# A change to a kernel

A Trainium2 kernel in raw Bass. Each change is traced through the code before it is run; then its result is given, and at the end why.

## The inputs

From the reference program:

~~~python
kernel_name = 'mk_gnn_preln_d2_gnn_r8_0fe3b5'
~~~

The reference program's inputs, by name, type and shape:

~~~text
x: float32 [6250, 64]
src: int32 [200000]
dst: int32 [200000]
edge_attr_64: float32 [200000, 64]
edge_weight: float32 [200000]
L0_gnn_W: float32 [64, 64]
L0_gnn_b: float32 [64]
L1_gnn_W_msg: float32 [128, 64]
L1_gnn_b_msg: float32 [64]
L1_gnn_W_upd: float32 [64, 64]
L1_gnn_b_upd: float32 [64]
L1_gnn_eps: float32 [1]
~~~

## The kernel

This version passes the check below. Parts that the changes do not touch are left out, as marked.

~~~python
import concourse.bass as bass
from concourse import mybir
from contextlib import ExitStack
def two_layer_gnn(
    nc: bass.Bass,
    x: bass.AP,
    src: bass.AP,
    dst: bass.AP,
    edge_attr: bass.AP,
    edge_weight: bass.AP,
    W0: bass.AP,
    b0: bass.AP,
    W_msg: bass.AP,
    b_msg: bass.AP,
    W_upd: bass.AP,
    b_upd: bass.AP,
    eps: bass.AP,
    out: bass.AP,
):
    fp32 = mybir.dt.float32
    i32 = mybir.dt.int32
    u16 = mybir.dt.uint16
# ... lines 23 to 25 left out
    ALU = mybir.AluOpType
    ACT = mybir.ActivationFunctionType
    AX = mybir.AxisListType
    N, D = x.shape
    E = src.shape[0]
    P = 128
    NB = -(-N // P)
    FULL = N // P
    TAIL = N - FULL * P
    KB = 7
    UNITS = NB // KB
    assert UNITS * KB == NB and FULL == NB - 1 and TAIL > 0
    KD = KB * D
    FIRST = UNITS // 2 + 1
    J = 8
    G = P * J
    SLOTS = 4
    NG = -(-E // G)
    NG = -(-NG // SLOTS) * SLOTS
    BODIES = NG // SLOTS
    LAST = NG - 1
    assert (NG - 1) * G < E <= NG * G
    TWICE = NG * G - E
    assert TWICE % J == 0
    WIN = 72
    MAXW = -(-N // WIN)
    DA = D + 1
    HALF = (P, NG - P)
    ROWS2 = (HALF[1] - 1) // 16 * 16
    LN_EPS = 1e-5
    DEG_EPS = 1e-6
    JG = J - 1
    EXTRA = ((1, 1), (1, 1))
    YS = 2
    TWOS = BODIES // 2
    assert BODIES % 2 == 1 and not EXTRA[0][YS // 2] == 0
    JP = [[JG - (s % 2 == 1 and EXTRA[layer][s // 2]) for s in range(SLOTS)] for layer in range(2)]
    JPY = [JP[0], [JP[0][s] - (s == YS) for s in range(SLOTS)]]
    GATHERED = [TWOS * (JPY[0][s] + JPY[1][s]) + JPY[0][s] for s in range(SLOTS)]
    SPLIT = 3
    PAIRS = NG // 2
    PE2 = 2 * P
    PE3 = 3 * P
    h0_table = nc.dram_tensor("h0_table", (N, D), fp32, kind="Internal").ap()
    p1_table = nc.dram_tensor("p1_table", (N, D), fp32, kind="Internal").ap()
    last_src = nc.dram_tensor("last_src", (2, KB, NG, P), i16, kind="Internal").ap()
    QB = (KB + 1) // 2
    BANK = 512
    assert QB * P == BANK and KB * DA <= BANK
    CONSTS = 7
    ctx = ExitStack()
    with ctx:
        def sb(name, shape, dt=fp32):
            return ctx.enter_context(nc.sbuf_tensor(name, shape, dt))
        def sem(name):
            return ctx.enter_context(nc.semaphore(name))
# ... lines 82 to 91 left out
        scale1 = sb("scale1", [P, 1])
# ... lines 93 to 100 left out
        def prep(flat, n):
            return flat[:, n * 2 * G:(n + 1) * 2 * G].rearrange("p (h e) -> p h e", h=2)
# ... lines 103 to 106 left out
        src_raw, dst_raw = prep(flat_i, 0), prep(flat_i, 1)
        src_f, dst_f, w_raw = prep(flat_f, 2), prep(flat_f, 3), prep(flat_f, 4)
# ... lines 109 to 111 left out
        stat = sb("stat", [P, 2, 4])
        stat_i = sb("stat_i", [P, 2, 1], i32)
        once = 10 * G + 2 * P + 2 * KB * P
        row_f = flat_f[0:1, once:once + 3 * NG].rearrange("a (q g) -> a q g", q=3)
        minus_row = flat_f[0:1, once + 3 * NG:once + 4 * NG]
        base_bc = flat_f[:, once + 4 * NG:once + 5 * NG]
        row_i = sb("row_i", [1, NG, 4], i32)
        x_sb = sb("x_sb", [P, NB, D])
        h_sb = sb("h_sb", [P, NB, D])
        sq = sb("sq", [P, 2, KB, D])
        ln_m = sb("ln_m", [P, 4, NB])
        ln_eps = sb("ln_eps", [P, 1])
        deg = sb("deg", [P, 2, KB])
        sums_sb = sb("sums_sb", [P, N + WIN])
        idx = sb("idx", [P, SLOTS, J], i32)
        rows = sb("rows", [P, SLOTS, J, DA])
        ea = sb("ea", [P, SLOTS, J * D])
        eT = sb("eT", [P, J // 2 * P])
        room = sb("room", [P, 4 * J * D])
        pre = room[:, 0:2 * J * D].rearrange("p (i e) -> p i e", i=2)
        msg = room[:, 2 * J * D:].rearrange("p (i e) -> p i e", i=2)
        hT = room[:, 0:2 * BANK].rearrange("p (i q e) -> p i q e", i=2, q=QB)
        dw = sb("dw", [P, SLOTS, 2, J])
        onehot = sb("onehot", [P, 2, J, WIN])
        spare = h_sb[:, :, :].rearrange("p n d -> p (n d)")
# ... lines 137 to 147 left out
        ps = ctx.enter_context(nc.psum_tensor("ps", [P, 8, 512], fp32))
# ... lines 149 to 152 left out
        psU = [ps[:, 1 + i, 0:KB * DA] for i in range(2)]
# ... lines 154 to 163 left out
        s_dst = sem("dst_loaded")
# ... lines 165 to 171 left out
        s_dstf = sem("dst_is_float")
# ... lines 173 to 176 left out
        s_stat_t = sem("group_stats_transposed")
        s_rowf = sem("base_row_ready")
        s_base_ps = sem("base_broadcast")
        s_tables = sem("edge_tables_ready")
        s_ln = sem("layer_norm_step")
        s_sub = [sem("centred0"), sem("centred1")]
        s_sq = [sem("squared0"), sem("squared1")]
        s_var = [sem("variance0_ready"), sem("variance1_ready")]
        s_std = [sem("std0_ready"), sem("std1_ready")]
        s_h = [sem("h0_ready"), sem("h1_ready")]
        s_tabw = [sem(f"table{n}_written") for n in range(2)]
        s_agg = sem("sums0_multiplied")
        s_x1 = sem("x1_ready")
        s_ht = sem("h1_transposed")
        s_htc = sem("h1_T_copied")
        s_seed = sem("sums_seeded")
        s_scale = sem("scale_ready")
        s_cleared = sem("weight_sums_cleared")
        s_last = sem("last_sources_ready")
        s_lastw = sem("last_sources_written")
        s_bc = [[sem(f"src_broadcast{n}_{i}") for i in range(2)] for n in range(2)]
        s_pick = [sem("pick0_ready"), sem("pick1_ready")]
        s_picked = [sem("picked0"), sem("picked1")]
        s_prow = [sem("picked_rows0_ready"), sem("picked_rows1_ready")]
        s_xpicked = [sem("extra0_picked"), sem("extra1_picked")]
# ... lines 202 to 237 left out
        def width(layer, i):
            return PE3 if EXTRA[layer][i] else PE2
        def extras(layer, b, i):
            return b * sum(EXTRA[layer]) + sum(EXTRA[layer][0:i + 1])
        def unit(t, u):
            return t[:, u * KB:(u + 1) * KB, :]
        def nodes(u):
            return sums_sb[0:D, u * KB * P:(u + 1) * KB * P].rearrange("f (n p) -> f n p", p=P)
        def block_nodes(n):
            return sums_sb[:, n * P:(n + 1) * P]
        @block.sync
        def _(sp):
# ... lines 250 to 253 left out
            sp.sem_inc(s_done, SLOTS)
            def blocks(table, lo, hi):
                return table[lo * P:hi * P, :].rearrange("(n p) d -> p n d", p=P)
            def load_edges(to, a, loaded):
                sp.dma_start(to[:, 0, :], a[0:P * G].rearrange("(r e) -> r e", e=G)).then_inc(loaded, 16)
                sp.dma_start(to[0:ROWS2, 1, :],
                             a[P * G:(P + ROWS2) * G].rearrange("(r e) -> r e", e=G)).then_inc(loaded, 16)
                sp.dma_start(to[ROWS2:HALF[1] - 1, 1, :],
                             a[(P + ROWS2) * G:LAST * G].rearrange("(r e) -> r e", e=G)).then_inc(loaded, 16)
                sp.dma_start(to[HALF[1] - 1:HALF[1], 1, :],
                             a[E - G:E].rearrange("(r e) -> r e", e=G)).then_inc(loaded, 16)
            def load_x(u):
                if u < UNITS - 1:
                    sp.dma_start(unit(x_sb, u), blocks(x, u * KB, (u + 1) * KB)).then_inc(s_x[u], 16)
                else:
                    sp.dma_start(x_sb[:, u * KB:FULL, :], blocks(x, u * KB, FULL)).then_inc(s_x[u], 16)
                    sp.dma_start(x_sb[0:TAIL, FULL, :], x[FULL * P:N, :]).then_inc(s_x[u], 16)
            for u in range(UNITS - 1):
                load_x(u)
# ... lines 273 to 277 left out
            def store(table, u, done):
                if u < UNITS - 1:
                    sp.dma_start(blocks(table, u * KB, (u + 1) * KB), unit(h_sb, u)).then_inc(done, 16)
                else:
                    sp.dma_start(blocks(table, u * KB, FULL), h_sb[:, u * KB:FULL, :]).then_inc(done, 16)
                    sp.dma_start(table[FULL * P:N, :], h_sb[0:TAIL, FULL, :]).then_inc(done, 16)
            def load_bc(layer, q, i):
                v = last_src[1].rearrange("k g e -> k (g e)")[:, bass.ds(q * PE2, PE2)].rearrange(
                    "(a k) n -> a k n", a=1)
                sp.dma_start(src_bc[:, i, :, 0:PE2], v.to_broadcast([P, KB, PE2])).then_inc(s_bc[layer][i], 16)
                if EXTRA[layer][i]:
                    v = last_src[0].rearrange("k g e -> k (g e)")[:, bass.ds(q * PE2 + P, P)].rearrange(
                        "(a k) n -> a k n", a=1)
                    sp.dma_start(src_bc[:, i, :, PE2:PE3], v.to_broadcast([P, KB, P])).then_inc(s_bc[layer][i], 16)
            for u in range(UNITS):
                sp.wait_ge(s_h[0], u + 1)
                store(h0_table, u, s_tabw[0])
            sp.wait_ge(s_last, 1)
            for t in range(2):
                sp.dma_start(last_src[t, :, 0:P, :].rearrange("k g e -> g k e"),
                             src_last[:, 0, t, :, :]).then_inc(s_lastw, 16)
                sp.dma_start(last_src[t, :, P:NG, :].rearrange("k g e -> g k e"),
                             src_last[0:HALF[1], 1, t, :, :]).then_inc(s_lastw, 16)
            sp.wait_ge(s_lastw, 64)
            for i in range(2):
                load_bc(0, i, i)
            sp.wait_ge(s_const, CONSTS)
            sp.dma_start(W0_sb[0:D, 0:D], W0).then_inc(s_w, 16)
            sp.dma_start(W0_sb[D:DA, 0:D], b0.rearrange("(a n) -> a n", a=1)).then_inc(s_w, 16)
            sp.dma_start(bm_bc[:, :], b_msg.rearrange("(a n) -> a n", a=1).to_broadcast([P, D])).then_inc(s_w, 16)
            for h in range(2):
                sp.dma_start(W1a_sb[h * D:(h + 1) * D, h * D:(h + 1) * D], W_msg[0:D, :]).then_inc(s_w, 16)
                sp.dma_start(W1b_sb[h * D:(h + 1) * D, h * D:(h + 1) * D], W_msg[D:2 * D, :]).then_inc(s_w, 16)
            for h in range(2):
                sp.dma_start(Wu_sb[h * D:(h + 1) * D, :], W_upd).then_inc(s_w, 16)
            sp.dma_start(bu_bc[:, :], b_upd.rearrange("(a n) -> a n", a=1).to_broadcast([P, D])).then_inc(s_w, 16)
            sp.dma_start(eps_sb[:, :], eps.rearrange("(a n) -> a n", a=1).to_broadcast([P, 1])).then_inc(s_w, 16)
            def load_ea(g, s):
                at = E - G if isinstance(g, int) and g == LAST else g * G
                v = edge_attr[bass.ds(at, G), :].rearrange("(p j) d -> p (j d)", j=J)
                sp.dma_start(ea[:, s, :], v).then_inc(s_ea[s], 16)
            for s in range(SLOTS):
                load_ea(s, s)
            def next_bc(layer, b, s):
                sp.wait_ge(s_pick[layer], 2 * b + (s // 2 + 2))
                load_bc(layer, 2 * b + (s // 2 + 3), (s // 2 + 1) % 2)
            def load_y(c):
                v = last_src[0].rearrange("k g e -> k (g e)")[:, bass.ds((c * (2 * SLOTS) + (SLOTS + YS)) * P, P)]
                sp.dma_start(src_y[:, :, 0:P], v.rearrange("(a k) n -> a k n", a=1).to_broadcast([P, KB, P])
                             ).then_inc(s_bcy, 16)
# ... lines 328 to 373 left out
        def _(pool):
            nc.gpsimd.memset(ident[:, :], 0.0).then_inc(s_identf, 1)
            pool.wait_ge(s_identf, 1)
            nc.gpsimd.affine_select(out=ident[:, :], in_=ident[:, :], compare_op=ALU.not_equal, fill=1.0,
                                    base=0, pattern=[[-1, P]], channel_multiplier=1).then_inc(s_const, 1)
            nc.gpsimd.iota(iota_i[:, :], pattern=[[1, WIN]], base=0, channel_multiplier=0).then_inc(s_const, 1)
            nc.gpsimd.memset(rows[:, :, :, D:DA], 1.0).then_inc(s_const, 1)
            nc.gpsimd.iota(node_i[:, :], pattern=[[KB * P, UNITS]], base=0,
                           channel_multiplier=1).then_inc(s_const, 1)
            pool.wait_ge(s_src, 64)
            nc.gpsimd.tensor_copy(src_f[:, 0, :], src_raw[:, 0, :])
            nc.gpsimd.tensor_copy(src_f[0:HALF[1], 1, :], src_raw[0:HALF[1], 1, :]).then_inc(s_srcf, 1)
            nc.gpsimd.memset(sums_sb[:, :], 0.0).then_inc(s_zero, 1)
            for layer, table in ((0, h0_table), (1, p1_table)):
                if layer == 1:
                    pool.wait_ge(s_agg, UNITS)
                    nc.gpsimd.memset(sums_sb[D:DA, :], 0.0).then_inc(s_cleared, 1)
                pool.wait_ge(s_tabw[layer], (UNITS + 1) * 16)
                def gathers(turn, tiles):
                    for s in range(SLOTS):
                        pool.wait_ge(s_const, CONSTS)
                        pool.wait_ge(s_idx[s], turn)
                        pool.wait_ge(s_used[s], turn)
                        if s == 0:
                            pool.sem_inc(s_passed, 1)
                        for j in range(tiles[s]):
                            nc.gpsimd.indirect_dma_start(
                                out=rows[:, s, j, 0:D], out_offset=None, in_=table[:, :],
                                in_offset=bass.IndirectOffsetOnAxis(ap=idx[:, s, j:j + 1].bitcast(u32), axis=0),
                            ).then_inc(s_gat[s], 16)
# ... lines 404 to 413 left out
        def _(act):
            def copy_dw(layer, g, slot):
                if layer == 0:
                    nc.scalar.copy(dw[:, slot, 1, :].unsqueeze(2), w_tab[:, :, bass.ds(g, 1)])
                nc.scalar.copy(dw[:, slot, 0, :].unsqueeze(2), dst_tab[:, :, bass.ds(g, 1)]).then_inc(s_dw[layer], 1)
            def copy_idx(g, s):
                nc.scalar.copy(idx[:, s, :].unsqueeze(2), src_tab[:, :, bass.ds(g, 1)]).then_inc(s_idx[s], 1)
            def square(layer, u):
                act.wait_ge(s_sub[layer], u + 1)
                if u >= 2:
                    act.wait_ge(s_var[layer], u - 1)
                nc.scalar.activation(sq[:, u % 2, :, :], unit(h_sb, u), ACT.Square).then_inc(s_sq[layer], 1)
            def root(layer, u):
                at = slice(u * KB, (u + 1) * KB)
                act.wait_ge(s_var[layer], u + 1)
                nc.scalar.activation(ln_m[:, 2, at], ln_m[:, 1, at], ACT.Sqrt, bias=ln_eps[:, 0:1],
                                     scale=1.0 / D).then_inc(s_std[layer], 1)
            def high(layer, u):
                nc.scalar.copy(unit(parts, u)[:, :, 0:D], unit(h_sb, u)).then_inc(s_hi[layer], 1)
            def middle(layer, u):
                act.wait_ge(s_rest[layer], u + 1)
                nc.scalar.copy(unit(parts, u)[:, :, D:2 * D], sq[:, u % 2, :, :]).then_inc(s_mid[layer], 1)
            def take(first, to, done):
                for half in range(2):
                    r = HALF[half]
                    act.wait_ge(s_tr, first + half + 1)
                    for m in range(2):
                        last = nc.scalar.copy(
                            to[:, 4 * m:4 * m + 4, half * P:half * P + r],
                            psR[half][:, m, :].rearrange("p (j g) -> p j g", g=P)[:, :, 0:r])
                    last.then_inc(done, 1)
            for u in range(UNITS + 1):
                if u < UNITS:
                    square(0, u)
                if u:
                    root(0, u - 1)
            take(0, src_tab, s_srct)
            act.wait_ge(s_srct, 2)
            for s in range(SLOTS):
                copy_idx(s, s)
            act.wait_ge(s_dst, 64)
            nc.scalar.copy(dst_f[:, 0, :], dst_raw[:, 0, :])
            nc.scalar.copy(dst_f[0:HALF[1], 1, :], dst_raw[0:HALF[1], 1, :]).then_inc(s_dstf, 1)
            for half in range(2):
                r = HALF[half]
                v = src_f[0:r, half, :].rearrange("r (p j) -> r j p", j=J)[:, JG - 1:J, :]
                for k in range(KB):
                    last = nc.scalar.activation(src_last[0:r, half, :, k, :], v, ACT.Copy, bias=-float(k * P))
            last.then_inc(s_last, 1)
            act.wait_ge(s_h[0], UNITS)
            for u in range(UNITS):
                high(0, u)
            take(2, dst_tab, s_dwt)
            for u in range(UNITS):
                middle(0, u)
# ... lines 469 to 473 left out
            def hot(layer, b, s):
                act.wait_ge(s_dw[layer], b * SLOTS + (s + 1))
                act.wait_ge(s_done, b * SLOTS + (layer * NG + s + 1))
                for j in range(J):
                    last = nc.scalar.activation(hots[s][:, j, :], iota[:, :], ACT.Abs, scale=-1.0,
                                                bias=dw[:, s, 0, j:j + 1])
                last.then_inc(s_dist[layer], 1)
                act.wait_ge(s_dist[layer], b * SLOTS + (s + 1))
                nc.scalar.activation(hots[s], hots[s], ACT.Relu, scale=-1.0,
                                     bias=1.0).then_inc(s_oh[layer], 1)
# ... lines 484 to 486 left out
            def first(c, odd, last_body):
                b = c * 2 + odd
                for s in range(SLOTS):
                    g = b * SLOTS + s
                    hot(0, b, s)
                    act.wait_ge(s_gat[s], c * (16 * (JPY[0][s] + JPY[1][s])) + 16 * (JPY[0][s] + odd * JPY[1][s]))
                    if last_body:
                        copy_idx(s, s)
                    else:
                        copy_idx((b + 1) * SLOTS + s, s)
                    act.wait_ge(s_dw[0], g + 1)
                    act.wait_ge(s_prow[0], g + 2)
                    if s % 2 and EXTRA[0][s // 2]:
                        act.wait_ge(s_xrow[0], extras(0, b, s // 2))
                    if odd and s == YS:
                        act.wait_ge(s_yrow, c + 2)
                    for j in range(J):
                        last = nc.scalar.activation(wrows[s][:, j, :], rows[:, s, j, :], ACT.Copy,
                                                    scale=dw[:, s, 1, j:j + 1])
                    last.then_inc(s_used[s], 1)
                    act.wait_ge(s_done, g + 3)
                    if last_body and s >= 2:
                        copy_dw(1, s - 2, s - 2)
                    else:
                        copy_dw(0, g + 2, (s + 2) % SLOTS)
            with act.Fori(0, TWOS) as c:
                for odd in range(2):
                    first(c, odd, False)
            first(TWOS, 0, True)
            act.wait_ge(s_scale, 1)
            def copy_hT(v):
                act.wait_ge(s_ht, v + 1)
                if v >= 2:
                    act.wait_ge(s_tab, v - 1)
                    act.wait_ge(s_seed, v - 1)
                nc.scalar.copy(hT[:, v % 2, 0:QB - 1, :], psH[v % 2][:, 0:QB - 1, :])
                nc.scalar.copy(hT[0:D, v % 2, QB - 1, :], psH[v % 2][0:D, QB - 1, :]).then_inc(s_htc, 1)
            def seed(v):
                act.wait_ge(s_htc, v + 1)
                nc.scalar.activation(nodes(v)[:, 0:KB:2, :], hT[0:D, v % 2, :, :], ACT.Copy,
                                     scale=scale1[0:D, 0:1])
                nc.scalar.activation(nodes(v)[:, 1:KB:2, :], hT[D:P, v % 2, 0:QB - 1, :], ACT.Copy,
                                     scale=scale1[D:P, 0:1]).then_inc(s_seed, 1)
            def high_of(u):
                act.wait_ge(s_tabc, u + 1)
                high(1, u)
            act.wait_ge(s_picked[0], NG)
            for u in range(UNITS):
                if u >= 3:
                    copy_hT(u - 3)
                if u >= UNITS - 2:
                    high_of(u - (UNITS - 2))
                square(1, u)
                if u:
                    root(1, u - 1)
                if u >= 3:
                    seed(u - 3)
            copy_hT(UNITS - 3)
            root(1, UNITS - 1)
            copy_hT(UNITS - 2)
            seed(UNITS - 3)
            copy_hT(UNITS - 1)
            middle(1, 0)
            middle(1, 1)
            high_of(2)
            high_of(3)
            seed(UNITS - 2)
            for u in range(2, UNITS):
                middle(1, u)
                if u + 2 < UNITS:
                    high_of(u + 2)
            seed(UNITS - 1)
            def message(b, s):
                act.wait_ge(s_et, b * SLOTS + (s + 1))
                nc.scalar.copy(eT[:, :], psT[:, :]).then_inc(s_etc, 1)
                hot(1, b, s)
                act.wait_ge(s_used[s], b + (1 + BODIES + 1))
                nc.scalar.activation(msgs[s], pre[:, s % 2, :], ACT.Gelu_apprx_tanh).then_inc(s_msg, 1)
            act.wait_ge(s_tabw[1], (UNITS + 1) * 16)
            act.wait_ge(s_parts[1], UNITS)
            with act.Fori(0, BODIES - 1) as b:
                for s in range(SLOTS):
                    message(b, s)
                    act.wait_ge(s_done, b * SLOTS + (NG + s + 3))
# ... lines 571 to 577 left out
            for u in range(UNITS):
                act.wait_ge(s_fin_b, u + 1)
                nc.scalar.activation(unit(h_sb, u), unit(h_sb, u), ACT.Gelu_apprx_tanh).then_inc(s_fin_g, 1)
        @block.tensor
        def _(pe):
            pe.wait_ge(s_const, CONSTS)
            def turn(a, half, to):
                r = HALF[half]
                v = a[0:r, half, :].rearrange("r (p j) -> r j p", j=J)
                for j in range(J):
                    last = nc.tensor.transpose(to[:, j // 4, (j % 4) * P:(j % 4) * P + r],
                                               v[:, j, :], ident[0:r, 0:r])
                last.then_inc(s_tr, 1)
# ... lines 591 to 599 left out
            last.then_inc(s_stat_t, 1)
            pe.wait_ge(s_dstf, 1)
            pe.wait_ge(s_srct, 1)
            turn(dst_f, 0, psR[0])
# ... lines 604 to 625 left out
            def extra(layer, i, half):
                for n in range(half * NB // 2, (half + 1) * NB // 2):
                    last = nc.tensor.matmul(psX, pick[layer][i][:, n, PE2:PE3], parts[:, n, :],
                                            start=(n == 0), stop=(n == NB - 1))
                return last
            def next_gathers(layer, b, s):
                i = (s + 1) // 2 % 2
                if s % 2:
                    gather(layer, b, s, 1)
                    if EXTRA[layer][i]:
                        pe.wait_ge(s_xrow[layer], extras(layer, b + (s + 1) // SLOTS, i) - 1)
                        extra(layer, i, 0)
                else:
                    if EXTRA[layer][i]:
                        extra(layer, i, 1).then_inc(s_xpicked[layer], 1)
                    gather(layer, b, s, 1)
            def gather_y(c):
                pe.wait_ge(s_ypick, c + 1)
                pe.wait_ge(s_yrow, c + 1)
                for n in range(NB):
                    last = nc.tensor.matmul(psY, pick_y[:, n, :], parts[:, n, :], start=(n == 0), stop=(n == NB - 1))
                last.then_inc(s_ypicked, 1)
            def product(layer, s, lhs, width, sets, done):
                for j in range(J):
                    at = j % sets * width
                    last = nc.tensor.matmul(psW[s % 2][at:at + width, :], lhs(j), hots[s][:, j, :],
                                            start=(j < sets), stop=(j >= J - sets))
                last.then_inc(done[layer], 1)
            def window(layer, b, s, lhs, width, sets):
                pe.wait_ge(s_oh[layer], b * SLOTS + (s + 1))
                pe.wait_ge(s_acc[layer], b * SLOTS + (s + 1))
                product(layer, s, lhs, width, sets, s_win)
            def more_flags(b):
                return pe.value_load(row_i[0:1, bass.ds(b * SLOTS, 1), 3], min_val=0, max_val=2 ** SLOTS - 1)
            def more_windows(layer, b, s, lhs, width, sets, more):
                g = b * SLOTS + s
                with pe.If((more & (1 << s)) > 0):
                    count = pe.value_load(row_i[0:1, bass.ds(g, 1), 1], min_val=1, max_val=MAXW)
                    before = pe.value_load(row_i[0:1, bass.ds(g, 1), 2], min_val=0, max_val=MAXW * NG)
                    with pe.Fori(0, count - 1) as i:
                        pe.wait_ge(s_more_oh[layer], before + i + 1)
                        product(layer, s, lhs, width, sets, s_more_win)
            idle = ident[:, :].bitcast(bf16)
            def busy(n):
                for _ in range(n):
                    nc.tensor.matmul(psG[0], idle[:, 0:P], idle[:, 0:SPLIT * D], start=True, stop=True)
# ... lines 672 to 676 left out
            def first(c, odd, last_body):
                b = c * 2 + odd
                for s in range(SLOTS):
                    if not (last_body and s == SLOTS - 1):
                        next_gathers(0, b, s)
                    if odd and s == YS - 2:
                        gather_y(c)
                    if s == 0:
                        more = more_flags(b)
                    if s % 2:
                        for r in (s - 1, s):
                            if last_body and r == SLOTS - 1:
                                pe.wait_ge(s_prow[0], NG)
                                busy(52)
                            pe.wait_ge(s_used[r], b + 2)
                            window(0, b, r, lambda j, r=r: wrows[r][:, j, :], DA, 1)
                        for r in (s - 1, s):
                            more_windows(0, b, r, lambda j, r=r: wrows[r][:, j, :], DA, 1, more)
# ... lines 695 to 701 left out
            def sums_product(u, rows_of, W, width, to):
                for k in range(KB):
                    last = nc.tensor.matmul(to[:, k * width:(k + 1) * width], block_nodes(u * KB + k)[0:rows_of, :], W,
                                            start=True, stop=True)
                return last
            for u in range(UNITS + 4):
                if u < UNITS:
                    if u >= 2:
                        pe.wait_ge(s_x1, u - 1)
                    sums_product(u, DA, W0_sb[:, :], DA, psU[u % 2]).then_inc(s_agg, 1)
                if u <= UNITS:
                    busy(16)
                if 3 <= u < UNITS + 3:
                    v = u - 3
                    pe.wait_ge(s_h[1], v + 1)
                    if v >= 2:
                        pe.wait_ge(s_htc, v - 1)
                    for q in range(QB):
                        w = min(2, KB - 2 * q) * D
# ... lines 721 to 724 left out
                if u >= 4:
                    v = u - 4
                    pe.wait_ge(s_htc, v + 1)
                    if v >= 2:
                        pe.wait_ge(s_tabc, v - 1)
# ... lines 730 to 734 left out
            def edge_transpose(b, s, shift):
                slot = (s + shift) % SLOTS
                g = b * SLOTS + (s + shift)
                pe.wait_ge(s_ea[slot], (b + (s + shift) // SLOTS + 1) * 16)
                if shift:
                    pe.wait_ge(s_etc, g)
                for q in range(J // 2):
                    last = nc.tensor.transpose(psT[:, q * P:(q + 1) * P], ea[:, slot, q * P:(q + 1) * P],
                                               ident[:, :])
                last.then_inc(s_et, 1)
            def edge_product(b, s, shift):
                g = b * SLOTS + (s + shift)
                pe.wait_ge(s_etc, g + 1)
                if shift:
                    pe.wait_ge(s_used[s], b + (1 + BODIES + 1))
                for q in range(J // 2):
                    last = nc.tensor.matmul(psM[:, q * P:(q + 1) * P], eT[:, q * P:(q + 1) * P],
                                            W1b_sb[:, :], start=True, stop=True)
                last.then_inc(s_em, 1)
# ... lines 754 to 789 left out
        def _(dve):
            at = [0, 0]
            def meta(ins):
                at[0] += 1
                ins.then_inc(s_dvm, 1)
                dve.wait_ge(s_dvm, at[0])
            def step(ins):
                at[1] += 1
                ins.then_inc(s_ln, 1)
                dve.wait_ge(s_ln, at[1])
# ... lines 800 to 806 left out
            def m(q, u):
                return ln_m[:, q, u * KB:(u + 1) * KB]
            def mb(q, u):
                return m(q, u).unsqueeze(2).to_broadcast([P, KB, D])
            def centre(layer, u):
                step(nc.vector.tensor_reduce(m(0, u), unit(x_sb, u), AX.X, ALU.add))
                nc.vector.scalar_tensor_tensor(out=unit(h_sb, u), in0=mb(0, u), scalar=-1.0 / D,
                                               in1=unit(x_sb, u), op0=ALU.mult,
                                               op1=ALU.add).then_inc(s_sub[layer], 1)
            def variance(layer, u):
                dve.wait_ge(s_sq[layer], u + 1)
                nc.vector.tensor_reduce(m(1, u), sq[:, u % 2, :, :], AX.X, ALU.add).then_inc(s_var[layer], 1)
            def normed(layer, u):
                dve.wait_ge(s_std[layer], u + 1)
                step(nc.vector.reciprocal(m(3, u), m(2, u)))
                nc.vector.scalar_tensor_tensor(out=unit(h_sb, u), in0=unit(h_sb, u), scalar=0.0,
                                               in1=mb(3, u), op0=ALU.max, op1=ALU.mult).then_inc(s_h[layer], 1)
            def rest(layer, u):
                dve.wait_ge(s_hi[layer], u + 1)
                if u >= 2:
                    dve.wait_ge(s_parts[layer], u - 1)
                nc.vector.tensor_tensor(sq[:, u % 2, :, :], unit(h_sb, u), unit(parts, u)[:, :, 0:D],
                                        ALU.subtract).then_inc(s_rest[layer], 1)
            def low(layer, u):
                dve.wait_ge(s_mid[layer], u + 1)
                nc.vector.tensor_tensor(unit(parts, u)[:, :, 2 * D:3 * D], sq[:, u % 2, :, :],
                                        unit(parts, u)[:, :, D:2 * D], ALU.subtract).then_inc(s_parts[layer], 1)
            for u in range(UNITS + 2):
                if u < UNITS:
                    dve.wait_ge(s_x[u], 32 if u == UNITS - 1 else 16)
                    centre(0, u)
                if u >= 2:
# ... lines 839 to 844 left out
            meta(nc.vector.memset(minus_row[:, :], -1.0))
            dve.wait_ge(s_dstf, 1)
            for half in range(2):
                r = HALF[half]
# ... lines 849 to 863 left out
            nc.vector.tensor_tensor_scan(row_f[:, 2, :], row_f[:, 1, :], minus_row[:, :], 0.0,
                                         ALU.add, ALU.add).then_inc(s_rowf, 1)
            dve.wait_ge(s_rowf, 1)
            meta(nc.vector.scalar_tensor_tensor(out=row_f[:, 2, :], in0=row_f[:, 2, :], scalar=1.0,
# ... lines 868 to 883 left out
            def onehots(layer, slot, done):
                nc.vector.tensor_tensor(hots[slot], iota[:, :].unsqueeze(1).to_broadcast([P, J, WIN]),
                                        dw[:, slot, 0, :].unsqueeze(2).to_broadcast([P, J, WIN]),
                                        ALU.is_equal).then_inc(done, 1)
            def sources(layer, i, turn):
                dve.wait_ge(s_bc[layer][i], turn * (32 if width(layer, i) == PE3 else 16))
            def pick_half(layer, i, half):
                w = width(layer, i)
                for c in range(0, FIRST) if half == 0 else range(FIRST, UNITS):
                    last = nc.vector.tensor_scalar(pick[layer][i][:, c * KB:(c + 1) * KB, :], src_bc[:, i, :, 0:w],
                                                   node_f[:, c:c + 1], None, ALU.is_equal)
                if half == 1:
                    last.then_inc(s_pick[layer], 1)
                return last
            def next_pick(layer, b, s):
                if s % 2:
                    dve.wait_ge(s_picked[layer], b * SLOTS + (s + 1))
                    dve.wait_ge(s_pick[layer], 2 * b + (s + 3) // 2)
                    sources(layer, (s + 3) // 2 % 2, b + ((s + 3) // 4 + 1))
                    pick_half(layer, (s + 3) // 2 % 2, 0)
                else:
                    pick_half(layer, (s // 2 + 1) % 2, 1)
            def second_pick(layer):
                dve.wait_ge(s_pick[layer], 1)
                sources(layer, 1, 1)
                pick_half(layer, 1, 0)
            def picked_rows(layer, b, s, shift):
                slot = (s + shift) % SLOTS
                dve.wait_ge(s_picked[layer], b * SLOTS + (s + shift + 1))
                nc.vector.tensor_reduce(rows[:, slot, JG, 0:D], psG[slot % 2].rearrange("p (q d) -> p d q", q=SPLIT),
                                        AX.X, ALU.add).then_inc(s_prow[layer], 1)
            def extra_rows(layer, b, s):
                dve.wait_ge(s_xpicked[layer], extras(layer, b, s // 2))
                nc.vector.tensor_reduce(rows[:, s + 1, JG - 1, 0:D], psX.rearrange("p (q d) -> p d q", q=SPLIT),
                                        AX.X, ALU.add).then_inc(s_xrow[layer], 1)
            def pick_y_part(c, lo, hi):
                if lo == 0:
                    dve.wait_ge(s_bcy, c * 16 + 16)
                for k in range(lo, hi):
                    last = nc.vector.tensor_scalar(pick_y[:, k * KB:(k + 1) * KB, :], src_y[:, :, 0:P],
                                                   node_f[:, k:k + 1], None, ALU.is_equal)
                if hi == UNITS:
                    last.then_inc(s_ypick, 1)
            def y_rows(c):
                dve.wait_ge(s_ypicked, c + 1)
                nc.vector.tensor_reduce(rows[:, YS, JG - 1, 0:D], psY.rearrange("p (q d) -> p d q", q=SPLIT),
                                        AX.X, ALU.add).then_inc(s_yrow, 1)
            def more_flags(b):
                return dve.value_load(row_i[0:1, bass.ds(b * SLOTS, 1), 3], min_val=0, max_val=2 ** SLOTS - 1)
            def base_of(b, s):
                return dve.value_load(row_i[0:1, bass.ds(b * SLOTS + s, 1), 0], min_val=0, max_val=N - 1)
            def sums(layer, b, s, width, base, more):
# ... lines 936 to 939 left out
                to = sums_sb[0:width, bass.ds(base, WIN)]
                nc.vector.tensor_tensor(to, to, psW[par][0:width, :], ALU.add).then_inc(s_acc[layer], 1)
                with dve.If((more & (1 << s)) > 0):
                    count = dve.value_load(row_i[0:1, bass.ds(g, 1), 1], min_val=1, max_val=MAXW)
# ... lines 944 to 946 left out
                    with dve.Fori(0, count - 1) as i:
                        k = before + i + 1
                        nc.vector.tensor_scalar_add(dw[:, s, 0, :], dw[:, s, 0, :],
                                                    -float(WIN)).then_inc(s_more_dw[layer], 1)
                        dve.wait_ge(s_more_dw[layer], k)
                        onehots(layer, s, s_more_oh[layer])
# ... lines 953 to 955 left out
                        to = sums_sb[0:width, bass.ds(at_node, WIN)]
                        nc.vector.tensor_tensor(to, to, psW[par][0:width, :], ALU.add).then_inc(s_more_acc[layer], 1)
                        dve.wait_ge(s_more_acc[layer], k)
                nc.vector.memset(tick[:, s:s + 1], 0.0).then_inc(s_done, 1)
# ... lines 960 to 970 left out
            def first(c, odd, last_body):
                b = c * 2 + odd
                for s in range(SLOTS):
                    if not last_body or s == 0:
                        next_pick(0, b, s)
                    if s == 0:
                        more = more_flags(b)
                    if last_body and s == 0:
                        nc.vector.memset(x_sb[:, FULL, :], 0.0).then_inc(s_pad, 1)
                    if s % 2 == 0:
                        base0 = base_of(b, s)
                    else:
                        base1 = base_of(b, s)
                    if last_body and s == 2:
                        pick_half(1, 0, 1)
                    if not (last_body and s == SLOTS - 1):
                        if s % 2 == 0 and EXTRA[0][s // 2]:
                            extra_rows(0, b, s)
                        picked_rows(0, b, s, 1)
                    if odd and s == YS - 1:
                        y_rows(c)
                    if not odd and not last_body and s % 2:
                        pick_y_part(c, s // 2 * (UNITS // 2), UNITS // 2 if s == 1 else UNITS)
                    if last_body and s == 1:
                        dve.wait_ge(s_picked[0], NG - 2)
                        dve.wait_ge(s_pick[0], PAIRS)
                        sources(1, 0, 1)
                        pick_half(1, 0, 0)
                    if s % 2:
                        sums(0, b, s - 1, DA, base0, more)
                        sums(0, b, s, DA, base1, more)
            with dve.Fori(0, TWOS) as c:
                for odd in range(2):
                    first(c, odd, False)
            first(TWOS, 0, True)
            def residual(u):
                dve.wait_ge(s_agg, u + 1)
                dve.wait_ge(s_x[u], 64 if u == UNITS - 1 else 32)
                agg = psU[u % 2].rearrange("p (n f) -> p n f", f=DA)
                step(nc.vector.tensor_scalar_add(deg[:, 0, :], agg[:, :, D], DEG_EPS))
                step(nc.vector.reciprocal(deg[:, 1, :], deg[:, 0, :]))
                step(nc.vector.tensor_tensor(unit(h_sb, u), agg[:, :, 0:D],
                                             deg[:, 1, :].unsqueeze(2).to_broadcast([P, KB, D]), ALU.mult))
                nc.vector.scalar_tensor_tensor(out=unit(x_sb, u), in0=unit(h_sb, u), scalar=0.0, in1=unit(x_sb, u),
                                               op0=ALU.max, op1=ALU.add).then_inc(s_x1, 1)
                dve.wait_ge(s_x1, u + 1)
            def table_rows(u):
                dve.wait_ge(s_tab, u + 1)
                nc.vector.tensor_tensor(unit(h_sb, u), psP[u % 2].rearrange("p (n d) -> p n d", d=D),
                                        bm_bc[:, :].unsqueeze(1).to_broadcast([P, KB, D]), ALU.add).then_inc(s_tabc, 1)
            dve.wait_ge(s_w, 16 * 11)
            nc.vector.tensor_scalar_add(scale1[:, :], eps_sb[:, :], 1.0).then_inc(s_scale, 1)
            dve.wait_ge(s_scale, 1)
            for u in range(UNITS + 4):
                if u < UNITS:
                    residual(u)
                    centre(1, u)
                if 2 <= u < UNITS + 2:
                    normed(1, u - 2)
                if 1 <= u <= UNITS:
                    variance(1, u - 1)
                if u >= 4:
                    table_rows(u - 4)
                if u == UNITS + 1:
                    rest(1, 0)
                    rest(1, 1)
                if u == UNITS + 2:
                    low(1, 0)
            low(1, 1)
            rest(1, 2)
            for u in range(2, UNITS):
                if u + 1 < UNITS:
                    rest(1, u + 1)
                low(1, u)
            dve.wait_ge(s_seed, UNITS)
            dve.wait_ge(s_cleared, 1)
            dve.wait_ge(s_picked[0], NG)
            second_pick(1)
            def message_sum(b, s, shift):
                slot = (s + shift) % SLOTS
                g = b * SLOTS + (s + shift)
                dve.wait_ge(s_em, g + 1)
                dve.wait_ge(s_gat[slot], 16 * GATHERED[slot]
                            + (b + (s + shift) // SLOTS + 1) * (16 * JP[1][slot]))
                dve.wait_ge(s_prow[1], g + 2)
                if slot % 2 and EXTRA[1][slot // 2]:
                    dve.wait_ge(s_xrow[1], extras(1, b, slot // 2))
                dve.wait_ge(s_msg, g + 1)
                nc.vector.tensor_tensor(pre[:, slot % 2, :].rearrange("p (j d) -> p j d", d=D),
                                        psM.rearrange("p (j d) -> p j d", d=D), rows[:, slot, :, 0:D],
                                        ALU.add).then_inc(s_used[slot], 1)
            picked_rows(1, 0, 0, 0)
            message_sum(0, 0, 0)
# ... lines 1064 to 1084 left out
            for u in range(UNITS + 1):
                if u < UNITS:
                    dve.wait_ge(s_fin_mm, u + 1)
                    nc.vector.tensor_tensor(unit(h_sb, u), psN[u % 2].rearrange("p (n d) -> p n d", d=D),
                                            bu_bc[:, :].unsqueeze(1).to_broadcast([P, KB, D]),
                                            ALU.add).then_inc(s_fin_b, 1)
                if u:
                    dve.wait_ge(s_fin_g, u)
                    nc.vector.tensor_tensor(unit(h_sb, u - 1), unit(h_sb, u - 1), unit(x_sb, u - 1),
                                            ALU.add).then_inc(s_fin, 1)
_INS = ["x", "src", "dst", "edge_attr_64", "edge_weight", "L0_gnn_W", "L0_gnn_b", "L1_gnn_W_msg",
        "L1_gnn_b_msg", "L1_gnn_W_upd", "L1_gnn_b_upd", "L1_gnn_eps"]
_OUTS = [((6250, 64), "float32")]
def kernel(**inputs):
# ... lines 1099 to 1104 left out
    for name in _INS:
        a = _np.ascontiguousarray(inputs[name])
        arrays[f"in_{name}_dram"] = a
        args.append(nc.dram_tensor(f"in_{name}_dram", a.shape, _mybir.dt.from_np(a.dtype), kind="ExternalInput").ap())
    for i, (shape, dtype) in enumerate(_OUTS):
        dt = _mybir.dt.from_np(_np.dtype(dtype))
        args.append(nc.dram_tensor(f"out_{i}_dram", shape, dt, kind="ExternalOutput").ap())
# ... lines 1112 to 1116 left out
~~~

## The check

Each version is built for the chip and then run in the instruction-level simulator with its race detector on. The run must end, and the outputs must be finite and agree with the reference within bounds. A version can fail by a data race, a semaphore race, a deadlock, NaN or inf, wrong values, a read of memory that it has not written, or a refusal by the build. The simulator fills memory that was never written with NaN and refuses most reads of bytes that still belong to an earlier tile. The race detector takes semaphore waits and drains, with what follows from them, as order. Queue order serves between TensorE's matmuls and transposes, except in the row-tile case below; on another engine it does not order a compute instruction's write after an earlier compute instruction's read, whatever the distance. It also counts as data races, when nothing orders them, two engines on one PSUM bank and 32-partition quadrant, reads included; two matmuls from different row tiles of one tiling mode into one bank and quadrant; and two Pool instructions in which different Q7 cores both read or both write the same 16 partitions, the cores being counted from each operand's start partition. A wait on an engine's compute instruction covers its earlier compute instructions. Most reads of SBUF or PSUM bytes last written under another tensor's name are refused, padding included.

## Change 1, to the kernel above

~~~diff
--- before.py
+++ after.py
@@ -121,7 +121,7 @@
         sq = sb("sq", [P, 2, KB, D])
         ln_m = sb("ln_m", [P, 4, NB])
         ln_eps = sb("ln_eps", [P, 1])
-        deg = sb("deg", [P, 2, KB])
+        deg = sb("deg", [P, 2, 2, KB])
         sums_sb = sb("sums_sb", [P, N + WIN])
         idx = sb("idx", [P, SLOTS, J], i32)
         rows = sb("rows", [P, SLOTS, J, DA])
@@ -186,6 +186,8 @@
         s_h = [sem("h0_ready"), sem("h1_ready")]
         s_tabw = [sem(f"table{n}_written") for n in range(2)]
         s_agg = sem("sums0_multiplied")
+        s_deg = sem("weight_sum_inverted")
+        s_mean = sem("sums0_scaled")
         s_x1 = sem("x1_ready")
         s_ht = sem("h1_transposed")
         s_htc = sem("h1_T_copied")
@@ -384,10 +386,20 @@
             nc.gpsimd.tensor_copy(src_f[:, 0, :], src_raw[:, 0, :])
             nc.gpsimd.tensor_copy(src_f[0:HALF[1], 1, :], src_raw[0:HALF[1], 1, :]).then_inc(s_srcf, 1)
             nc.gpsimd.memset(sums_sb[:, :], 0.0).then_inc(s_zero, 1)
+            pool.wait_ge(s_dst, 64)
+            nc.gpsimd.tensor_copy(dst_f[:, 0, :], dst_raw[:, 0, :])
+            nc.gpsimd.tensor_copy(dst_f[0:HALF[1], 1, :], dst_raw[0:HALF[1], 1, :]).then_inc(s_dstf, 1)
             for layer, table in ((0, h0_table), (1, p1_table)):
                 if layer == 1:
-                    pool.wait_ge(s_agg, UNITS)
-                    nc.gpsimd.memset(sums_sb[D:DA, :], 0.0).then_inc(s_cleared, 1)
+                    for v in range(UNITS):
+                        pool.wait_ge(s_agg, v + 1)
+                        hi = (v + 1) * KB * P if v < UNITS - 1 else N + WIN
+                        nc.gpsimd.memset(sums_sb[D:DA, v * KB * P:hi], 0.0).then_inc(s_cleared, 1)
+                        pool.wait_ge(s_htc, v + 1)
+                        nc.gpsimd.tensor_scalar(nodes(v)[:, 0:KB:2, :], hT[0:D, v % 2, :, :], scale1[0:D, 0:1], None,
+                                                ALU.mult)
+                        nc.gpsimd.tensor_scalar(nodes(v)[:, 1:KB:2, :], hT[D:P, v % 2, 0:QB - 1, :], scale1[D:P, 0:1],
+                                                None, ALU.mult).then_inc(s_seed, 1)
                 pool.wait_ge(s_tabw[layer], (UNITS + 1) * 16)
                 def gathers(turn, tiles):
                     for s in range(SLOTS):
@@ -451,9 +463,6 @@
             act.wait_ge(s_srct, 2)
             for s in range(SLOTS):
                 copy_idx(s, s)
-            act.wait_ge(s_dst, 64)
-            nc.scalar.copy(dst_f[:, 0, :], dst_raw[:, 0, :])
-            nc.scalar.copy(dst_f[0:HALF[1], 1, :], dst_raw[0:HALF[1], 1, :]).then_inc(s_dstf, 1)
             for half in range(2):
                 r = HALF[half]
                 v = src_f[0:r, half, :].rearrange("r (p j) -> r j p", j=J)[:, JG - 1:J, :]
@@ -521,41 +530,41 @@
                     act.wait_ge(s_seed, v - 1)
                 nc.scalar.copy(hT[:, v % 2, 0:QB - 1, :], psH[v % 2][:, 0:QB - 1, :])
                 nc.scalar.copy(hT[0:D, v % 2, QB - 1, :], psH[v % 2][0:D, QB - 1, :]).then_inc(s_htc, 1)
-            def seed(v):
-                act.wait_ge(s_htc, v + 1)
-                nc.scalar.activation(nodes(v)[:, 0:KB:2, :], hT[0:D, v % 2, :, :], ACT.Copy,
-                                     scale=scale1[0:D, 0:1])
-                nc.scalar.activation(nodes(v)[:, 1:KB:2, :], hT[D:P, v % 2, 0:QB - 1, :], ACT.Copy,
-                                     scale=scale1[D:P, 0:1]).then_inc(s_seed, 1)
+            def mean(u):
+                act.wait_ge(s_deg, u + 1)
+                agg = psU[u % 2].rearrange("p (n f) -> p n f", f=DA)
+                for k in range(KB):
+                    last = nc.scalar.activation(h_sb[:, u * KB + k, :], agg[:, k, 0:D], ACT.Relu,
+                                                scale=deg[:, u % 2, 1, k:k + 1])
+                last.then_inc(s_mean, 1)
             def high_of(u):
                 act.wait_ge(s_tabc, u + 1)
                 high(1, u)
             act.wait_ge(s_picked[0], NG)
+            mean(0)
             for u in range(UNITS):
                 if u >= 3:
                     copy_hT(u - 3)
-                if u >= UNITS - 2:
-                    high_of(u - (UNITS - 2))
+                if u + 1 < UNITS:
+                    mean(u + 1)
+                else:
+                    high_of(0)
+                    high_of(1)
                 square(1, u)
                 if u:
                     root(1, u - 1)
-                if u >= 3:
-                    seed(u - 3)
             copy_hT(UNITS - 3)
             root(1, UNITS - 1)
             copy_hT(UNITS - 2)
-            seed(UNITS - 3)
             copy_hT(UNITS - 1)
             middle(1, 0)
             middle(1, 1)
             high_of(2)
             high_of(3)
-            seed(UNITS - 2)
             for u in range(2, UNITS):
                 middle(1, u)
                 if u + 2 < UNITS:
                     high_of(u + 2)
-            seed(UNITS - 1)
             def message(b, s):
                 act.wait_ge(s_et, b * SLOTS + (s + 1))
                 nc.scalar.copy(eT[:, :], psT[:, :]).then_inc(s_etc, 1)
@@ -1003,16 +1012,15 @@
                 for odd in range(2):
                     first(c, odd, False)
             first(TWOS, 0, True)
+            def inverted(u):
+                dve.wait_ge(s_agg, u + 1)
+                agg = psU[u % 2].rearrange("p (n f) -> p n f", f=DA)
+                step(nc.vector.tensor_scalar_add(deg[:, u % 2, 0, :], agg[:, :, D], DEG_EPS))
+                nc.vector.reciprocal(deg[:, u % 2, 1, :], deg[:, u % 2, 0, :]).then_inc(s_deg, 1)
             def residual(u):
-                dve.wait_ge(s_agg, u + 1)
                 dve.wait_ge(s_x[u], 64 if u == UNITS - 1 else 32)
-                agg = psU[u % 2].rearrange("p (n f) -> p n f", f=DA)
-                step(nc.vector.tensor_scalar_add(deg[:, 0, :], agg[:, :, D], DEG_EPS))
-                step(nc.vector.reciprocal(deg[:, 1, :], deg[:, 0, :]))
-                step(nc.vector.tensor_tensor(unit(h_sb, u), agg[:, :, 0:D],
-                                             deg[:, 1, :].unsqueeze(2).to_broadcast([P, KB, D]), ALU.mult))
-                nc.vector.scalar_tensor_tensor(out=unit(x_sb, u), in0=unit(h_sb, u), scalar=0.0, in1=unit(x_sb, u),
-                                               op0=ALU.max, op1=ALU.add).then_inc(s_x1, 1)
+                dve.wait_ge(s_mean, u + 1)
+                nc.vector.tensor_tensor(unit(x_sb, u), unit(h_sb, u), unit(x_sb, u), ALU.add).then_inc(s_x1, 1)
                 dve.wait_ge(s_x1, u + 1)
             def table_rows(u):
                 dve.wait_ge(s_tab, u + 1)
@@ -1021,9 +1029,12 @@
             dve.wait_ge(s_w, 16 * 11)
             nc.vector.tensor_scalar_add(scale1[:, :], eps_sb[:, :], 1.0).then_inc(s_scale, 1)
             dve.wait_ge(s_scale, 1)
+            inverted(0)
             for u in range(UNITS + 4):
                 if u < UNITS:
                     residual(u)
+                    if u + 1 < UNITS:
+                        inverted(u + 1)
                     centre(1, u)
                 if 2 <= u < UNITS + 2:
                     normed(1, u - 2)
@@ -1043,7 +1054,7 @@
                     rest(1, u + 1)
                 low(1, u)
             dve.wait_ge(s_seed, UNITS)
-            dve.wait_ge(s_cleared, 1)
+            dve.wait_ge(s_cleared, UNITS)
             dve.wait_ge(s_picked[0], NG)
             second_pick(1)
             def message_sum(b, s, shift):
~~~

### Trace

1. Hunks in order.
 - `deg` grows to `[P, 2, 2, KB]`, 56 bytes more per partition. New semaphores `s_deg` and `s_mean`.
 - Pool takes the `dst_f` copies and `s_dstf`. At layer 1 it clears row 64 of `sums_sb` unit by unit (`s_cleared`) and seeds `nodes(v)` from `hT` and `scale1` (`s_seed`).
 - ACT loses the `dst_f` copies and `seed`. It gains `mean`, which reads `psU` (banks 1 and 2) and `deg`, writes `h_sb` and increments `s_mean`. `high_of(0)` and `high_of(1)` both fall at u = 6.
 - DVE splits `residual` into `inverted` and a single add. Its wait on `s_cleared` becomes `UNITS`.

2. Constants: N = 6250 and D = 64 give NB = 49, UNITS = 7, KB*P = 896, DA = 65, QB = 4 and N+WIN = 6322. The growth is small, so no space sum is needed.

3. `dst_f` on Pool. `pool.wait_ge(s_dst, 64)` precedes both copies, and they are the same int-to-fp32 form as the `src_f` copies. The increment sits on the second copy; the check lets it cover the first. The printed consumers are PE `pe.wait_ge(s_dstf, 1)` and DVE `dve.wait_ge(s_dstf, 1)`. ACT's removed `s_dst` wait served only the moved reads. ACT's read of `src_f` for `src_last` still follows `act.wait_ge(s_srct, 2)`, itself behind PE's use of `src_f`. The layout of `flat_f` is partly left out, but `prep` gives indices 1 and 3 separate ranges. Closed on the printed lines.

4. Clearing row 64. For v = 0 columns 0:896, for v = 3 columns 2688:3584, for v = 6 columns 5376:6322. PE's `sums_product(v)` reads those columns, unit 6 ending at 6272, and increments `s_agg` to v+1, which Pool awaits. The union is the whole row. DVE now waits for all seven increments before layer 1 sums.

5. Seeding operands. The first `tensor_scalar` has output and input `[64, 4, 128]`; the second has `[64, 3, 128]`, from partitions 64–127 to 0–63, with `scale1[D:P]` starting at 64 like its input. All are SBUF, so the Trainium skill's rule that GpSimd has no PSUM access is kept. `hT` is guarded by `pool.wait_ge(s_htc, v + 1)`. Is `scale1` written by then? ACT passes `act.wait_ge(s_scale, 1)` before any `copy_hT`, so `s_htc` carries that order to Pool.

6. Could Q7 cores collide? By the check, cores count from the operand start. Row 64 is written by core 0; both seeds write 0–63 with cores 0–3. The first seed reads 0–63 and the second 64–127, each with cores 0–3, so the loop has no 16-partition group served by two cores. The initial full-height Pool writes use core 4 on 64–79, but they are ordered: `s_dstf` leads through PE and the later chain to `s_agg`, which Pool awaits, covering the earlier memsets too. The layer 1 gathers come after the last seed and read `idx` on 128 partitions with no wait on `s_seed` before them. Those are DMAs rather than elementwise Pool instructions; whether the check counts their index read is not stated, so a small doubt stays.

7. Reuse of `hT`. `copy_hT(v)` for v >= 2 waits `s_seed >= v - 1`, so for v = 2 seed 0 is finished, and for v = 6 seed 4. `hT` shares bytes with `pre` inside `room`; DVE waits `s_seed >= UNITS` before the first `message_sum`, covering Pool's last read. PE's read is covered by `s_tab`. `nodes(v)` is overwritten only after PE has read it, by the `s_agg` wait.

8. `mean` and the PSUM banks. DVE's `inverted(u)` reads column D, then a `step` wait, then the reciprocal increments `s_deg`; ACT waits u+1 before reading the same bank. DVE's possible concurrent read is `inverted(u + 1)`, which uses the other bank, and it comes only after `residual(u)` awaited `s_mean >= u+1`. PE rewrites `psU[u % 2]` at u >= 2 after `s_x1 >= u - 1`, which implies `mean(u-2)` ended. Do other DVE reads such as `psP` share bank 1 or 2? PE already writes `psP` without ordering against the `psU` reads of that trip, so sharing would have raced in the earlier version. The bank lines themselves are left out.

9. `deg` slots. `inverted(2)` rewrites slot 0 after `residual(1)`, hence after `mean(1)` and `mean(0)`. That wait chain also orders the reciprocal's earlier read of column 0. `inverted(6)` follows `mean(5)` likewise.

10. `h_sb` changes writer from DVE to ACT. Its `spare` view has layer 0 users in left-out lines. `mean(0)` waits `s_deg`, and DVE reached that after `s_agg >= 1`, so earlier PE and DVE uses are covered; ACT's layer 0 reads were consumed through PE or DVE first. `residual(u)` waits `s_mean`, adds into `x_sb`, and waits `s_x1` before `centre(1, u)` overwrites `h_sb`. `square` then waits `s_sub`. Values agree: Relu of agg times the inverse equals the former multiply and max.

11. Circular waits. Start: `inverted(0)`, `mean(0)`, `residual(0)`, `inverted(1)`; then `mean(1)` precedes `square(1, 0)`, whose `centre` needs nothing later. Middle, u = 4: ACT does `copy_hT(1)`, needing PE trip 4 and `s_h[1] = 2` from DVE trip 3. `mean(5)` needs `s_agg = 6`, PE trip 5, after PE trip 4's wait `s_htc >= 1`, already met by `copy_hT(0)`. `normed(1, 2)` needs `root(1, 2)`, done in ACT trip 3. No cycle.

12. Last trips. At u = 6 ACT needs `s_tabc` 1 and 2, produced in DVE trips 4 and 5; both precede. `copy_hT(4)` needs seed 2 and PE trip 7; `root(1, 6)` needs variance 6 from DVE trip 7; `copy_hT(6)` needs PE trip 9 and `normed(1, 6)`, enabled by that root, and seed 4. Pool's seed 4 needs only `s_agg` 5 and `s_htc` 5. `low(1, 0)` at DVE trip 9 waits `middle(1, 0)`, which follows `copy_hT(6)`. All advance. Pool enters the layer 1 gathers after seed 6, and no seed waits on a gather.

13. Weighing. Each printed suspicion closes. The riskiest new access is Pool's cross-partition read of `hT`, closed by `pool.wait_ge(s_htc, v + 1)` and ACT's wait on `s_seed`. What remains is the core accounting beside the gathers and the left-out aliases. The forecast is a pass; a data race is the likeliest alternative.

Verdict before the run: it passes the check (chance of passing: 77 in 100).

### Result

The version failed with a data race.

~~~text
RaceCondition: Serialization hazard (Pool instruction with Q7 core 0 reading SBUF partitions 64-79 then Pool instruction with Q7 core 4 reading SBUF partitions 64-79): the earlier instruction is Pool instruction #1286 and engine Pool is only synchronized with Pool instructions through #1280 when the current instruction issues; two Q7 cores both reading, or both writing, the same 16 SBUF partitions at the same time can corrupt data and hang the Pool engine (seen on trn2 hardware). Make the Pool engine wait for the earlier instruction's completion before it issues the current one.
Earlier instruction:
I-721 :  PL TensorScalarPtr out=[dt.float32@sums_sb_set+5504:[[6322, 64], [256, 3], [1, 128]]] in=[dt.float32@room_set+131072:[[2048, 64], [1, 384]], dt.float32@scale1_set+64:[[1, 64], [1, 1]]] op0=AluOpType.mult reverse0=False op1=AluOpType.bypass reverse1=False apply_transpose=False is_tensor_scalar_addr=False is_scalar_tensor_tensor=False is_tensor_tensor_scan=False negate_second_output=False  update:S[sums_seeded]++1
Current instruction:
I-734 :  PL DMACopy out=[dt.float32@rows_set:[[2080, 128], [1, 64]]] in=[dt.float32@p1_table_set:[[64, 6250], [1, 64]], dt.uint32@idx_set:[[32, 128], [1, 1]], R[Pool_last_index_732]] queue=qPoolDynamic mode=Copy oob_is_err=True cce_op=AluOpType.bypass single_packet=False ant_dge_precooked=False  update:S[gathered0]+=16
~~~

## Trying a fix

Step 6 named this spot and left it as a doubt. Pool instruction #1286, I-721, is the last seed: core 0 reads 64-79. I-734, the gather, reads `idx` there with core 4, synchronized only through #1280. Pool must await all `UNITS` increments of `s_seed` after the loop.

~~~diff
--- before.py
+++ after.py
@@ -401,4 +401,5 @@
                         nc.gpsimd.tensor_scalar(nodes(v)[:, 1:KB:2, :], hT[D:P, v % 2, 0:QB - 1, :], scale1[D:P, 0:1],
                                                 None, ALU.mult).then_inc(s_seed, 1)
+                    pool.wait_ge(s_seed, UNITS)
                 pool.wait_ge(s_tabw[layer], (UNITS + 1) * 16)
                 def gathers(turn, tiles):
~~~

`s_seed` reaches 7 only when the second `tensor_scalar` of unit 6 completes, and that completion covers Pool's earlier clears and seeds. Every layer 1 gather then issues behind it. Nothing that Pool issues later feeds a seed, so no circular wait arises, and the counts of other engines stay as they were. The remaining risk is a fault later in layer 1, in left-out lines or in the values, which the first message hid. Chance of passing: 88 in 100.

The patched version passed the check.

The run confirms that ordering the gathers after the last seed is enough for the check; the patched version was not run on a chip. The patch cures the fault: one wait after the loop, met when unit 6's seeds end, also covers the earlier seeds and clears. It gives up only the overlap of the first layer 1 gather with the end of seeding. The change stays whole, and the printed lines show no other place to mend.

## Why change 1 failed

The check's rule on two Pool instructions decides the case, with cores counted from each operand's start. Before the change ACT did the seeding, so Pool had no such read of `hT[D:P]` and `scale1[D:P, 0:1]`, and the gathers needed no wait on it. A chip can be harmed: the message reports corruption and hangs on trn2, and the Trainium skill's GPSIMD page says consecutive Pool instructions are no barrier between cores.

The trace in hindsight. Step 6 reached the pair and let it go: "Those are DMAs rather than elementwise Pool instructions; whether the check counts their index read is not stated". The check names "two Pool instructions" without that exception, and the printed gather is issued on `nc.gpsimd` with `ap=idx[:, s, j:j + 1]`.

Step 13 then closed the riskiest access with `pool.wait_ge(s_htc, v + 1)` and ACT's wait. The first orders ACT's data before Pool. The second, in `copy_hT(6)`, reaches only `s_seed >= 5`, so neither covers the last two seeds.

Step 8's conclusion on the banks is not what failed: the patched version keeps `mean` and `inverted` unchanged.

To carry over. When work with an operand that does not start at partition 0 moves to Pool, count the Q7 cores of it and of the Pool instructions around it, indirect DMAs' index operands included. Where different cores both read, or both write, the same 16 partitions, look for an explicit Pool drain between the two, or a Pool wait that follows from the earlier one's completion, directly or through another engine.
